# A change to a kernel

A Trainium2 kernel in raw Bass for eight cores. Each change is traced through the code before it is run; then its result is given, and at the end why.

## The inputs

From the reference program:

~~~python
kernel_name = 'mk_macaron_d1_jaxref_1024_02a5f0'
def setup_inputs(seed: int = 0):
    np.random.seed(seed)
    _w = jnp.asarray
    def _L0_attn_setup():
        import jax, jax.numpy as jnp
        import numpy as np
        D_MODEL = 1024
        N_HEADS = 16
        HEAD_DIM = D_MODEL // N_HEADS
        key = jax.random.key(seed)
        ks = jax.random.split(key, 9)
        B, T = (2, 2048)
        s = 1.0 / np.sqrt(D_MODEL)
        x = jax.random.normal(ks[0], (B, T, D_MODEL), dtype=jnp.float32)
        Wq = jax.random.uniform(ks[1], (D_MODEL, D_MODEL), jnp.float32, -s, s)
        bq = jax.random.uniform(ks[2], (D_MODEL,), jnp.float32, -s, s)
        Wk = jax.random.uniform(ks[3], (D_MODEL, D_MODEL), jnp.float32, -s, s)
        bk = jax.random.uniform(ks[4], (D_MODEL,), jnp.float32, -s, s)
        Wv = jax.random.uniform(ks[5], (D_MODEL, D_MODEL), jnp.float32, -s, s)
        bv = jax.random.uniform(ks[6], (D_MODEL,), jnp.float32, -s, s)
        Wp = jax.random.uniform(ks[7], (D_MODEL, D_MODEL), jnp.float32, -s, s)
        bp = jax.random.uniform(ks[8], (D_MODEL,), jnp.float32, -s, s)
        return {'x': x, 'Wq': Wq, 'bq': bq, 'Wk': Wk, 'bk': bk, 'Wv': Wv, 'bv': bv, 'Wp': Wp, 'bp': bp}
    _L0_attn_in = _L0_attn_setup()
    def _L0_ffn_setup():
        import jax, jax.numpy as jnp
        import numpy as np
        E = 8
        K = 2
        D = 1024
        B, N = (4, 4096)
        DC = 512
        key = jax.random.key(seed)
        ks = jax.random.split(key, 6)
        x = jax.random.normal(ks[0], (B, N, D), jnp.float32)
        cond = jax.random.normal(ks[1], (B, N, DC), jnp.float32)
        mask = jnp.ones((B, N), jnp.float32)
        W_shared = jax.random.normal(ks[2], (D, D), jnp.float32) * 0.02
        W_expert = jax.random.normal(ks[3], (D, D), jnp.float32) * 0.02
        W_gate = jax.random.normal(ks[4], (D, E - 1), jnp.float32) * 0.02
        bias = jnp.zeros((D,), jnp.float32)
        return dict(x=x, cond=cond, mask=mask, W_shared=W_shared, W_expert=W_expert, W_gate=W_gate, bias=bias)
    _L0_ffn_in = _L0_ffn_setup()
    _d = {
        "L0_attn_x": _L0_attn_in["x"],
        "L0_attn_Wq": _L0_attn_in["Wq"],
        "L0_attn_bq": _L0_attn_in["bq"],
        "L0_attn_Wk": _L0_attn_in["Wk"],
        "L0_attn_bk": _L0_attn_in["bk"],
        "L0_attn_Wv": _L0_attn_in["Wv"],
        "L0_attn_bv": _L0_attn_in["bv"],
        "L0_attn_Wp": _L0_attn_in["Wp"],
        "L0_attn_bp": _L0_attn_in["bp"],
        "L0_ffn_cond": _L0_ffn_in["cond"],
        "L0_ffn_mask": _L0_ffn_in["mask"],
        "L0_ffn_W_shared": _L0_ffn_in["W_shared"],
        "L0_ffn_W_expert": _L0_ffn_in["W_expert"],
        "L0_ffn_W_gate": _L0_ffn_in["W_gate"],
        "L0_ffn_bias": _L0_ffn_in["bias"],
    }
    _x0 = _d["L0_attn_x"]
    _d["L0_attn_x"] = jax.random.normal(jax.random.fold_in(jax.random.key(seed), 1), (16, 2048, 1024), dtype=_x0.dtype)
    del _x0
    return _d
~~~

## The kernel

This version passes the check below. Parts that the changes do not touch are left out, as marked.

~~~python
import contextlib
import numpy as np
import concourse.bass as bass
import concourse.mybir as mybir
from concourse.bass_utils import run_bass_kernel_spmd
F32 = mybir.dt.float32
BF16 = mybir.dt.bfloat16
AF = mybir.ActivationFunctionType
ALU = mybir.AluOpType
AX = mybir.AxisListType
D = 1024
SEQ = 2048
NSEQ = 2
NCHUNK = 8
NTILE = 32
DCN = 8
HPN = 8
EPS = 1e-5
SCALE = 0.125
BOUND = -0.55 * SCALE
NXA = 6
NXC = 8
NXN = 4
NQK = 4
NST = 6
QUADS_HP = 20
NQUAD = NSEQ * HPN * QUADS_HP
def quad(k):
    hpg, r = divmod(k, QUADS_HP)
    s, hp = divmod(hpg, HPN)
    c = 0
    while r >= 2 * (c + 1):
        r -= 2 * (c + 1)
        c += 1
    return s, hp, c, 2 * r, hpg * 4 + c
def is_first(k):
    return quad(k)[3] == 0
def is_end(k):
    s, hp, c, j, u = quad(k)
    return j == 4 * c + 2
def is_diag(k):
    s, hp, c, j, u = quad(k)
    return j >= 4 * c
def k_off(c, j):
    return max(0, j - 4 * c) * 128
def ffn_order(l, i):
    out = []
    for t in range(4):
        for h in range(2):
            out.append(("f", l, 4 * i + t, h))
        if t:
            out.append(("sx", l, 4 * i + t - 1))
    out.append(("sx", l, 4 * i + 3))
    return out
def qkv_order(i):
    return ([("q", i, hp) for hp in range(HPN)] + [("k", i, hp) for hp in range(HPN)]
            + [("v", 4 * i + t, h) for t in range(4) for h in range(2)])
def a_order():
    parts = [[], []]
    o = parts[0]
# ... lines 61 to 84 left out
    for i in range(1, 9):
        if i == 5:
            o = parts[1]
        x = qkv_order(i - 1)
        aux = {k: [] for k in range(24)}
        if i < 8:
            aux[1].append(("r", 1, i))
            for t in range(4):
                aux[2 + t].append(("a", 1, 4 * i + t))
                aux[6 + t].append(("t", 1, 4 * i + t))
        if i < 7:
            for t in range(4):
                aux[4 + t].append(("ld", 4 * i + 4 + t))
                aux[8 + t].append(("st", 4 * i + 4 + t))
                aux[13 + t].append(("a", 0, 4 * i + 4 + t))
                aux[16 + t].append(("t", 0, 4 * i + 4 + t))
            aux[12].append(("r", 0, i + 1))
            aux[20].append(("ga", 0, i + 1))
            aux[22].append(("gb", 0, i + 1))
        for k, e in enumerate(x):
# ... lines 105 to 109 left out
            if k == 9:
                o.append(("n", 0, i - 1))
            if k == 17:
                o.append(("n", 1, i - 1))
        if i in (4, 8):
            o += [("b1", i // 4 - 1), ("b2", i // 4 - 1)]
        if i < 7:
            o += ffn_order(0, i + 1)
    return parts
def c_order():
    parts = [[], []]
    for i in range(9):
        o = parts[0] if i < 4 else parts[1]
        if i < 8:
            if i in (0, 4):
                o += [("ol", i)] + [("xl", 4 * i + t) for t in range(4)]
            for t in range(4):
                for h in range(2):
                    o.append(("p", 4 * i + t, h))
                    if i and t + h == 1:
                        o.append(("gb" if t else "ga", 1, i - 1))
            if i not in (3, 7):
                o += [("ol", i + 1)]
        rest = [("r", 2, i)] + [("a", 2, 4 * i + t) for t in range(4)] if i < 8 else []
        trs = [("t", 2, 4 * i + t) for t in range(4)] if i < 8 else []
        if i == 8:
            o += [("ga", 1, 7), ("gb", 1, 7)]
        if i:
            for e in ffn_order(1, i - 1):
                o.append(e)
                if e[0] == "f" and rest:
                    o.append(rest.pop(0))
        o += rest + trs
        if i < 7 and i + 1 != 4:
            o += [("xl", 4 * i + 4 + t) for t in range(4)]
    return parts
HEAVY = ("q", "k", "v", "f", "p")
def merge(quads, other, lead, tail):
    out = []
    weight = sum(e[0] in HEAVY for e in other)
    n, done, pos = len(quads) - tail, 0, 0
    while pos < len(other) and done < lead:
        done += other[pos][0] in HEAVY
        out.append(other[pos])
        pos += 1
    base = done
    for m, k in enumerate(quads):
        out.append(("qd", k))
        if k and is_end(k - 1):
            out.append(("oe", quad(k - 1)[4]))
        if k >= 3 and is_end(k - 3):
            out.append(("os", quad(k - 3)[4]))
        if k % QUADS_HP == 1 and (k // QUADS_HP + 1) % HPN:
            out.append(("al", k // QUADS_HP + 1))
        want = min(weight, base + (weight - base) * (m + 1) / n)
        while pos < len(other) and (done < want or other[pos][0] not in HEAVY):
            if other[pos][0] in HEAVY and done + 0.5 > want:
                break
            done += other[pos][0] in HEAVY
            out.append(other[pos])
            pos += 1
        if is_diag(k):
            out.append(("mk", k))
        if k and is_end(k - 1):
            out.append(("bc", quad(k - 1)[4]))
        if pos == len(other) and k // QUADS_HP == HPN - 1 and ("al", HPN) not in out:
            out.append(("al", HPN))
    assert pos == len(other)
    return out
def make_order():
    a0, a1 = a_order()
    c0, c1 = c_order()
    half = NQUAD // 2
    o = a0 + [("al", 0)]
    o += merge(range(half), a1, 6, 12)
    o += merge(range(half, NQUAD), c0, 0, 2)
    last = quad(NQUAD - 1)[4]
    o += [("qd", NQUAD), ("oe", last), ("bc", last), ("os", last)]
    return o + c1
ORDER = make_order()
SHARED = {}
# ... lines 191 to 194 left out
XNUSE = {}
# ... lines 196 to 198 left out
XNENTRY = {v: k for k, v in XNUSE.items()}
def qk_n(i, hp, is_k):
    return 16 * i + 8 * is_k + hp
def build_program():
    nc = bass.Bass("TRN2", target_bir_lowering=False)
    x_in = nc.dram_tensor("x", [NSEQ * SEQ, D], F32, kind="ExternalInput").ap()
    out = nc.dram_tensor("out", [NSEQ * SEQ, D], F32, kind="ExternalOutput").ap()
    wts = nc.dram_tensor("wts", [D, D], F32, kind="ExternalInput").ap()
    wte = nc.dram_tensor("wte", [D, D], F32, kind="ExternalInput").ap()
    wtq = nc.dram_tensor("wtq", [D, D], F32, kind="ExternalInput").ap()
    wtk = nc.dram_tensor("wtk", [D, D], F32, kind="ExternalInput").ap()
    wtv = nc.dram_tensor("wtv", [D, D], F32, kind="ExternalInput").ap()
    wtp = nc.dram_tensor("wtp", [D, D], F32, kind="ExternalInput").ap()
    wg = nc.dram_tensor("wg", [D, 7], F32, kind="ExternalInput").ap()
    b_q = nc.dram_tensor("b_q", [1, D], F32, kind="ExternalInput").ap()
    b_k = nc.dram_tensor("b_k", [1, D], F32, kind="ExternalInput").ap()
    b_v = nc.dram_tensor("b_v", [1, D], F32, kind="ExternalInput").ap()
    b_p = nc.dram_tensor("b_p", [1, D], F32, kind="ExternalInput").ap()
    b_f = nc.dram_tensor("b_f", [1, D], F32, kind="ExternalInput").ap()
    x1d = nc.dram_tensor("x1d", [NTILE, 128, D], F32, kind="Internal").ap()
    qd = nc.dram_tensor("qd", [NSEQ, HPN, 128, SEQ], BF16, kind="Internal").ap()
    kd = nc.dram_tensor("kd", [NSEQ, HPN, 128, SEQ], BF16, kind="Internal").ap()
    vd = nc.dram_tensor("vd", [NSEQ, 16, 128, D], BF16, kind="Internal").ap()
    od = nc.dram_tensor("od", [NSEQ, 4, HPN, 128, 512], BF16, kind="Internal").ap()
    with contextlib.ExitStack() as st:
        def sb(name, shape, dt):
            return st.enter_context(nc.sbuf_tensor(name, shape, dt))
        def sem(name):
            return st.enter_context(nc.semaphore(name))
        WF = sb("WF", [128, DCN, D], BF16)
        WP = sb("WP", [128, DCN, D], BF16)
        WQKV = sb("WQKV", [128, 3, DCN, D], BF16)
        WGT = sb("WGT", [128, DCN, 7], BF16)
        WGS = sb("WGS", [128, DCN, 7], F32)
        BQ = sb("BQ", [128, DCN], F32)
        BK = sb("BK", [128, DCN], F32)
        BV = sb("BV", [128, D], BF16)
        BP = sb("BP", [128, D], BF16)
        BF = sb("BF", [128, D], BF16)
        TRI = sb("TRI", [128, 128], BF16)
        IDE = sb("IDE", [128, 128], BF16)
        ONES = sb("ONES", [128, 128], BF16)
        SEL = sb("SEL", [128, 2, 128], BF16)
        BD = sb("BD", [128, 2, 32], BF16)
        ATT = sb("ATT", [128, 2, 3 * SEQ], BF16)
        PT = sb("PT", [128, 2, 4, 512], BF16)
        OS = sb("OS", [128, 2, 512], F32)
        DSB = sb("DSB", [128, 2, 512], BF16)
        LNR = sb("LNR", [128, 512], F32)
        RR = sb("RR", [128, 2, 512], F32)
        OTT = sb("OTT", [128, 2, 512], BF16)
        XC = sb("XC", [128, NXA, D], F32)
        XN = sb("XN", [128, NXN, D], BF16)
        XT1 = sb("XT1", [128, DCN, 512], BF16)
        XT2 = sb("XT2", [128, 2, DCN, 512], BF16)
        QKS = sb("QKS", [128, NQK, 512], BF16)
        SQ = sb("SQ", [128, 8, 512], BF16)
        VST = sb("VST", [128, 2, D], BF16)
        BNS = sb("BNS", [128, 2, 12], F32)
        MV = sb("MV", [128, 3, 2, 4, 2], F32)
        LV = sb("LV", [128, 3, 4], F32)
        RS = sb("RS", [128, 3, 2, 4], F32)
        GM = sb("GM", [128, 4], F32)
        GD = sb("GD", [128, 4, 8], F32)
        GE = sb("GE", [128, 4, 8], F32)
        G8 = sb("G8", [128, 4, 8], F32)
        GT = sb("GT", [128, 4], F32)
        GR = sb("GR", [128, 4], F32)
        GW = sb("GW", [128, 4, 2], F32)
        GG = sb("GG", [128, 4], F32)
        NQN = sb("NQN", [128, 2, 4], F32)
        NM = sb("NM", [128, 2], F32)
        NV = sb("NV", [128, 1], F32)
        DG = sb("DG", [128, 128], BF16)
        MB = sb("MB", [128, NSEQ, 4, 2], F32)
        PS = st.enter_context(nc.psum_tensor("PS", [128, 8, 512], F32))
        S_BANK, O_BANK, D_BANK, SH_BANK = 0, 4, 5, 6
        OTC = WQKV[:, 0, :, :].rearrange("p c (b f) -> p b c f", b=2)
        XCC = WQKV[:, 1:3, :, :].bitcast(F32).rearrange("p a c f -> p (a c) f").rearrange(
            "p (n m) f -> p n (m f)", n=NXC)
        STG = ATT[:, :, :].bitcast(F32).rearrange("p a f -> p (a f)").rearrange("p (n f) -> p n f", n=NST)
        BST = XT2[:, :, :, :].bitcast(F32).rearrange("p a c f -> p (a c f)").rearrange("p (n f) -> p n f", n=4)
        def xtile(l, n):
            return XC[:, n % NXA, :] if l < 2 else XCC[:, n % NXC, :]
        def sbank(e):
            return PS[:, SH_BANK + SHARED[e][0], :]
# ... lines 285 to 293 left out
        d_v = [sem("d_v%d" % i) for i in range(2)]
        d_al = [sem("d_al%d" % i) for i in range(2)]
        d_os = [sem("d_os%d" % i) for i in range(2)]
        d_ol = [sem("d_ol%d" % i) for i in range(2)]
# ... lines 298 to 300 left out
        p_pv = sem("p_values")
# ... lines 302 to 305 left out
        v_mk = sem("v_mask")
# ... lines 307 to 312 left out
        a_ex = sem("a_exp")
# ... lines 314 to 317 left out
        def filled(e, entry):
            b, m = SHARED[entry]
            e.wait_ge(p_sh[b], m + 1)
        def read_out(e, entry):
            b, m = SHARED[entry]
            e.wait_ge(r_sh[b], m + 1)
        def was_filled(instr, entry):
            instr.then_inc(p_sh[SHARED[entry][0]], 1)
        def was_read(instr, entry):
            instr.then_inc(r_sh[SHARED[entry][0]], 1)
        def diag_units(k):
            full, r = divmod(k, QUADS_HP)
            n = 16 * full
            for kk in range(k - r, k):
                n += 2 * is_diag(kk)
            return n
        def gpsimd_program(e):
            n = 0
            def const(instr):
                nonlocal n
                instr.then_inc(g_c, 1)
                n += 1
                e.wait_ge(g_c, n)
            const(e.memset(TRI[:, :], 0.0))
            const(e.affine_select(out=TRI[:, :], in_=TRI[:, :], compare_op=ALU.is_gt,
                                  fill=1.0, base=0, pattern=[[-1, 128]], channel_multiplier=1))
            const(e.memset(IDE[:, :], 0.0))
            const(e.affine_select(out=IDE[:, :], in_=IDE[:, :], compare_op=ALU.not_equal,
                                  fill=1.0, base=0, pattern=[[-1, 128]], channel_multiplier=1))
            const(e.memset(ONES[:, :], 1.0))
            const(e.memset(SEL[:, :, :], 0.0))
            const(e.memset(SEL[0:64, 0, 0:64], 1.0 / 32))
            const(e.memset(SEL[64:128, 0, 64:128], 1.0 / 32))
            const(e.memset(SEL[0:32, 1, 0:64], 1.0 / 32))
            const(e.memset(SEL[64:96, 1, 64:128], 1.0 / 32))
            const(e.memset(BD[:, :, :], 0.0))
            for b in range(2):
                const(e.memset(BD[0:64, b, 2 * b:2 * b + 1], 1.0))
                const(e.memset(BD[64:128, b, 2 * b + 1:2 * b + 2], 1.0))
            const(e.memset(GE[:, :, :], 0.0))
            assert n == G_CONST
            done = 0
            for en in ORDER:
                if en[0] == "a" and en[1] != 1:
                    l, m = en[1], en[2]
                    e.wait_ge(v_c, V_CONST)
                    e.wait_ge(v_a[l], m + 1)
                    x = xtile(l, m)
                    e.tensor_tensor(x, x, BF[:, :], ALU.add).then_inc(g_b[l], 1)
                elif en[0] == "xl":
                    m = en[1]
                    e.wait_ge(d_xc[m % NXC], 16 * (m // NXC + 1))
                    x = xtile(2, m)
                    e.tensor_tensor(x, x, BP[:, :], ALU.add).then_inc(g_b[1], 1)
                elif en[0] in ("q", "k"):
                    m = qk_n(en[1], en[2], en[0] == "k")
                    read_out(e, en)
                    if m >= 8:
                        filled(e, ("n", (m // 8 - 1) % 2, (m // 8 - 1) // 2))
                    q = QKS[:, m % NQK, :]
                    e.tensor_tensor(SQ[:, m % 8, :], q, q, ALU.mult).then_inc(g_sq, 1)
                elif en[0] == "bc":
                    u = en[1]
                    e.wait_ge(a_rc, u + 1)
                    e.wait_ge(v_oe, u + 1)
                    if u >= 2:
                        e.wait_ge(d_os[u % 2], 16 * (u // 2))
                    e.tensor_tensor(OTT[:, u % 2, :], OS[:, u % 2, :], RR[:, u % 2, :],
                                    ALU.mult).then_inc(g_ot, 1)
        G_CONST = 16
        V_CONST = 3
        def sync_program(e):
# ... lines 390 to 396 left out
            for en in ORDER:
# ... lines 398 to 433 left out
                elif en[0] == "v" and en[2] == 1:
# ... lines 435 to 437 left out
                    e.dma_start(out=vd[m // 16, m % 16], in_=VST[:, m % 2, :]).then_inc(d_v[m % 2], 16)
                elif en[0] == "al":
                    hpg = en[1]
                    s, hp = divmod(hpg, HPN)
                    if hp == 0:
                        last = qk_n(4 * s + 3, HPN - 1, 1)
                        for b in range(NQK):
                            e.wait_ge(d_qk[b], 16 * ((last - b) // NQK + 1))
                        for b in range(2):
                            e.wait_ge(d_v[b], 16 * 8 * (s + 1))
                    if hpg == 0:
                        e.wait_ge(a_wc, 32)
                    if hpg >= 2:
                        e.wait_ge(p_pv, QUADS_HP * (hpg - 1))
                    a = ATT[:, hpg % 2, :]
                    e.dma_start(out=a[:, 0:SEQ], in_=qd[s, hp]).then_inc(d_al[hpg % 2], 16)
                    e.dma_start(out=a[:, SEQ:2 * SEQ], in_=kd[s, hp]).then_inc(d_al[hpg % 2], 16)
                    e.dma_start(out=a[:, 2 * SEQ:3 * SEQ].rearrange("p (j f) -> p j f", j=16),
                                in_=vd[s, :, :, hp * 128:(hp + 1) * 128].rearrange(
                                    "j p f -> p j f")).then_inc(d_al[hpg % 2], 16)
                elif en[0] == "os":
                    u = en[1]
                    hpg, c = divmod(u, 4)
                    s, hp = divmod(hpg, HPN)
                    e.wait_ge(g_ot, u + 1)
                    e.dma_start(out=od[s, c, hp], in_=OTT[:, u % 2, :]).then_inc(d_os[u % 2], 16)
                elif en[0] == "ol":
                    i = en[1]
                    s, c = divmod(i, 4)
                    u = (s * HPN + HPN - 1) * 4 + c
# ... lines 468 to 472 left out
                    e.dma_start(out=OTC[:, i % 2, :, :],
                                in_=od[s, c].rearrange("h p f -> p h f")).then_inc(d_ol[i % 2], 16)
# ... lines 475 to 483 left out
        def tensor_program(e):
            e.wait_ge(g_c, G_CONST)
            e.wait_ge(v_c, V_CONST)
            def bank_free(en):
                b, m = SHARED[en]
                if m:
                    e.wait_ge(r_sh[b], m)
            def scores(k):
                s, hp, c, j, u = quad(k)
                a = ATT[:, (s * HPN + hp) % 2, :]
                if k % QUADS_HP == 0:
                    hpg = s * HPN + hp
                    e.wait_ge(d_al[hpg % 2], 48 * (hpg // 2 + 1))
                for m in range(2):
                    off = k_off(c, j + m)
                    if k:
                        e.wait_ge(a_ex, 2 * (k - 1) + m + 1)
                    for h in range(2):
                        i = e.matmul(PS[:, S_BANK + 2 * m + h, off:512],
                                     a[64 * h:64 * h + 64, SEQ + (j + m) * 128:SEQ + (j + m + 1) * 128],
                                     a[64 * h:64 * h + 64, c * 512 + off:(c + 1) * 512],
                                     start=True, stop=True)
                    i.then_inc(p_qk, 1)
            def values(k):
                s, hp, c, j, u = quad(k)
                end = 4 * c + 3
                a = ATT[:, (s * HPN + hp) % 2, :]
                e.wait_ge(a_ex, 2 * k + 2)
                if is_diag(k):
                    e.wait_ge(v_mk, diag_units(k) + 2)
                if j == 0 and u:
                    e.wait_ge(v_oe, u)
                for m in range(2):
                    off = k_off(c, j + m)
                    v = 2 * SEQ + (j + m) * 128
                    for h in range(2):
                        e.matmul(PS[64 * h:64 * h + 64, O_BANK, off:512],
                                 a[:, v + 64 * h:v + 64 * h + 64], PT[:, k % 2, 2 * m + h, off:512],
                                 start=(j + m == 0), stop=(j + m == end))
                for m in range(2):
                    off = k_off(c, j + m)
                    for h in range(2):
                        g = 2 * h + (m if c else 0)
                        i = e.matmul(PS[32 * g:32 * g + 32, D_BANK, off:512], ONES[:, 0:32],
                                     PT[:, k % 2, 2 * m + h, off:512],
                                     start=(j == 0 and (m == 0 or c > 0)),
                                     stop=(j + m >= end - (1 if c else 0)))
                i.then_inc(p_pv, 1)
            for en in ORDER:
                kind = en[0]
                if kind == "qd":
# ... lines 535 to 537 left out
                    if k:
                        values(k - 1)
# ... lines 540 to 608 left out
                elif kind == "bc":
# ... lines 610 to 612 left out
                    was_filled(e.matmul(sbank(en), SEL[:, 0 if u % 4 else 1, :], DSB[:, u % 2, :],
# ... lines 614 to 626 left out
        def vector_program(e):
            nch = 0
            def step(instr):
                nonlocal nch
                instr.then_inc(v_ch, 1)
                nch += 1
                e.wait_ge(v_ch, nch)
            def stats(l, n):
                i, t = divmod(n, 4)
                x = xtile(l, n)
                e.bn_stats(BNS[:, n % 2, 0:6], x[:, 0:512])
                step(e.bn_stats(BNS[:, n % 2, 6:12], x[:, 512:1024]))
                e.bn_aggr(MV[:, l, i % 2, t, :], BNS[:, n % 2, :]).then_inc(v_s[l], 1)
# ... lines 640 to 645 left out
            for en in ORDER:
# ... lines 647 to 728 left out
                elif kind == "n":
                    w, i = en[1], en[2]
                    filled(e, en)
                    was_read(e.reduce_max(NQN[:, w, i % 4:i % 4 + 1], sbank(en), axis=AX.X), en)
                elif kind == "b1":
                    read_out(e, ("n", 1, 4 * en[1] + 3))
                    step(e.tensor_reduce(NM[:, :], NQN[:, :, :], axis=AX.X, op=ALU.max))
                    step(e.tensor_scalar(NV[:, :], NM[:, 0:1], NM[:, 1:2], BOUND, ALU.add, ALU.mult))
                    e.tensor_scalar(DG[:, :], IDE[:, :], NV[:, 0:1], None, ALU.mult).then_inc(v_dg, 1)
                elif kind == "b2":
                    s = en[1]
                    filled(e, en)
                    i = e.tensor_reduce(MB[:, s, :, :],
# ... lines 742 to 744 left out
                elif kind == "mk":
                    k = en[1]
                    s, hp, c, j, u = quad(k)
                    for m in range(2):
                        off = k_off(c, j + m)
                        e.wait_ge(a_ex, 2 * k + m + 1)
                        p = PT[:, k % 2, 2 * m:2 * m + 2, off:off + 128]
                        e.tensor_tensor(p, p, TRI[:, :].unsqueeze(1).broadcast_to([128, 2, 128]),
                                        ALU.mult).then_inc(v_mk, 1)
                elif kind == "oe":
                    u = en[1]
                    k = (u // 4) * QUADS_HP + (2, 6, 12, 20)[u % 4]
                    e.wait_ge(p_pv, k)
# ... lines 758 to 771 left out
        def scalar_program(e):
            nch = 0
            for en in ORDER:
# ... lines 775 to 792 left out
                elif kind == "qd" and en[1] < NQUAD:
                    k = en[1]
                    s, hp, c, j, u = quad(k)
                    if k == 0 or k == NQUAD // 2:
                        read_out(e, ("b2", s))
                    for m in range(2):
                        off = k_off(c, j + m)
                        e.wait_ge(p_qk, 2 * k + m + 1)
                        if k >= 2:
                            e.wait_ge(p_pv, k - 1)
                        e.activation(PT[:, k % 2, 2 * m:2 * m + 2, off:512],
                                     PS[:, S_BANK + 2 * m:S_BANK + 2 * m + 2, off:512], AF.Exp,
                                     bias=MB[:, s, hp % 4, hp // 4:hp // 4 + 1], scale=SCALE).then_inc(a_ex, 1)
# ... lines 806 to 815 left out
        EPSC = EPS
# ... lines 817 to 823 left out
_NC_CACHE = {}
def _get_nc():
    if "nc" not in _NC_CACHE:
        _NC_CACHE["nc"] = build_program()
    return _NC_CACHE["nc"]
# ... lines 829 to 848 left out
    return np.concatenate(outs, axis=0)
def kernel(**inputs):
    return run_sharded(inputs["L0_attn_x"], inputs)
~~~

## The check

Each version is built for the chip and then run in the instruction-level simulator with its race detector on. The run must end, and the outputs must be finite and agree with the reference within bounds. A version can fail by a data race, a semaphore race, a deadlock, NaN or inf, wrong values, a read of memory that it has not written, or a refusal by the build. The simulator fills memory that was never written with NaN and refuses most reads of bytes that still belong to an earlier tile.

## Change 1, to the kernel above

~~~diff
--- before.py
+++ after.py
@@ -23,24 +23,29 @@
 NXN = 4
 NQK = 4
 NST = 6
-QUADS_HP = 20
-NQUAD = NSEQ * HPN * QUADS_HP
-def quad(k):
-    hpg, r = divmod(k, QUADS_HP)
-    s, hp = divmod(hpg, HPN)
-    c = 0
-    while r >= 2 * (c + 1):
-        r -= 2 * (c + 1)
-        c += 1
-    return s, hp, c, 2 * r, hpg * 4 + c
-def is_first(k):
-    return quad(k)[3] == 0
+QUADS = [(i // 4, i % 4, hp, j, i * HPN + hp) for i in range(NCHUNK) for hp in range(HPN)
+         for j in range(0, 4 * (i % 4) + 4, 2)]
+NQUAD = len(QUADS)
+NUNIT = NCHUNK * HPN
+START = [0] * (NUNIT + 1)
+DIAG = [0] * (NQUAD + 1)
+for _k, _q in enumerate(QUADS):
+    START[_q[4] + 1] = _k + 1
+    DIAG[_k + 1] = DIAG[_k] + 2 * (_q[3] >= 4 * _q[1])
+LAG = 2
+RING = 10240
+LOC, PRED = [], []
+for _u in range(NUNIT):
+    _size = 512 + 1024 * (_u // HPN % 4 + 1)
+    _pos = LOC[-1][1] if LOC else 0
+    if _pos + _size > RING:
+        _pos = 0
+    LOC.append((_pos, _pos + _size))
+    PRED.append(max([-1, _u - 4] + PRED[-1:] + [v for v in range(_u) if LOC[v][0] < _pos + _size and _pos < LOC[v][1]]))
 def is_end(k):
-    s, hp, c, j, u = quad(k)
-    return j == 4 * c + 2
+    return 0 <= k < NQUAD and k + 1 == START[QUADS[k][4] + 1]
 def is_diag(k):
-    s, hp, c, j, u = quad(k)
-    return j >= 4 * c
+    return 0 <= k < NQUAD and DIAG[k + 1] > DIAG[k]
 def k_off(c, j):
     return max(0, j - 4 * c) * 128
 def ffn_order(l, i):
@@ -56,8 +61,7 @@
     return ([("q", i, hp) for hp in range(HPN)] + [("k", i, hp) for hp in range(HPN)]
             + [("v", 4 * i + t, h) for t in range(4) for h in range(2)])
 def a_order():
-    parts = [[], []]
-    o = parts[0]
+    o = []
     o += [("ld", n) for n in range(4)]
     o += [("wl", j) for j in range(NST)]
     o += [("st", n) for n in range(4)] + [("r", 0, 0)] + [("a", 0, n) for n in range(4)]
@@ -82,110 +86,130 @@
         if e[0] == "f":
             j = cast.pop(0)
             o += [("wc", j), ("wl", j + NST)]
-    for i in range(1, 9):
-        if i == 5:
-            o = parts[1]
-        x = qkv_order(i - 1)
+    for i in range(NCHUNK):
         aux = {k: [] for k in range(24)}
-        if i < 8:
-            aux[1].append(("r", 1, i))
+        if i < 7:
+            aux[1].append(("r", 1, i + 1))
             for t in range(4):
-                aux[2 + t].append(("a", 1, 4 * i + t))
-                aux[6 + t].append(("t", 1, 4 * i + t))
-        if i < 7:
+                aux[2 + t].append(("a", 1, 4 * i + 4 + t))
+                aux[6 + t].append(("t", 1, 4 * i + 4 + t))
+        if i < 6:
             for t in range(4):
-                aux[4 + t].append(("ld", 4 * i + 4 + t))
-                aux[8 + t].append(("st", 4 * i + 4 + t))
-                aux[13 + t].append(("a", 0, 4 * i + 4 + t))
-                aux[16 + t].append(("t", 0, 4 * i + 4 + t))
-            aux[12].append(("r", 0, i + 1))
-            aux[20].append(("ga", 0, i + 1))
-            aux[22].append(("gb", 0, i + 1))
-        for k, e in enumerate(x):
+                aux[4 + t].append(("ld", 4 * i + 8 + t))
+                aux[8 + t].append(("st", 4 * i + 8 + t))
+                aux[13 + t].append(("a", 0, 4 * i + 8 + t))
+                aux[16 + t].append(("t", 0, 4 * i + 8 + t))
+            aux[12].append(("r", 0, i + 2))
+            aux[20].append(("ga", 0, i + 2))
+            aux[22].append(("gb", 0, i + 2))
+        for k, e in enumerate(qkv_order(i)):
             o.append(e)
             if cast:
                 j = cast.pop(0)
                 o += [("wc", j), ("wl", j + NST)]
             o += aux[k]
             if k == 9:
-                o.append(("n", 0, i - 1))
+                o.append(("n", 0, i))
             if k == 17:
-                o.append(("n", 1, i - 1))
-        if i in (4, 8):
-            o += [("b1", i // 4 - 1), ("b2", i // 4 - 1)]
+                o.append(("n", 1, i))
+            if k == 19:
+                o.append(("b1", i))
+            if k == 21:
+                o.append(("b2", i))
+        if i < 6:
+            o += ffn_order(0, i + 2)
+    return o
+def c_order():
+    o = []
+    for i in range(NCHUNK):
+        before, after = [], []
+        if i == 0:
+            o += [("xl", t) for t in range(4)]
+        if i:
+            f = ffn_order(1, i - 1)
+            half = len(f) // 2 if i == 7 else 0
+            before, after = f[:half], f[half:]
+            if i == 7:
+                before = [("ga", 1, 6), ("gb", 1, 6)] + before
+        if i in (0, 7):
+            o += [("ol", i)]
+        o += before
+        for t in range(4):
+            for h in range(2):
+                o.append(("p", 4 * i + t, h))
+                if 0 < i < 7 and t + h == 1:
+                    o.append(("gb" if t else "ga", 1, i - 1))
+        if i < 6:
+            o += [("ol", i + 1)]
+        rest = [("r", 2, i)] + [("a", 2, 4 * i + t) for t in range(4)]
+        for e in after:
+            o.append(e)
+            if e[0] == "f" and rest:
+                o.append(rest.pop(0))
+        o += rest + [("t", 2, 4 * i + t) for t in range(4)]
         if i < 7:
-            o += ffn_order(0, i + 1)
-    return parts
-def c_order():
-    parts = [[], []]
-    for i in range(9):
-        o = parts[0] if i < 4 else parts[1]
-        if i < 8:
-            if i in (0, 4):
-                o += [("ol", i)] + [("xl", 4 * i + t) for t in range(4)]
-            for t in range(4):
-                for h in range(2):
-                    o.append(("p", 4 * i + t, h))
-                    if i and t + h == 1:
-                        o.append(("gb" if t else "ga", 1, i - 1))
-            if i not in (3, 7):
-                o += [("ol", i + 1)]
-        rest = [("r", 2, i)] + [("a", 2, 4 * i + t) for t in range(4)] if i < 8 else []
-        trs = [("t", 2, 4 * i + t) for t in range(4)] if i < 8 else []
-        if i == 8:
-            o += [("ga", 1, 7), ("gb", 1, 7)]
-        if i:
-            for e in ffn_order(1, i - 1):
-                o.append(e)
-                if e[0] == "f" and rest:
-                    o.append(rest.pop(0))
-        o += rest + trs
-        if i < 7 and i + 1 != 4:
             o += [("xl", 4 * i + 4 + t) for t in range(4)]
-    return parts
+    return o + [("ga", 1, 7), ("gb", 1, 7)] + ffn_order(1, 7)
 HEAVY = ("q", "k", "v", "f", "p")
-def merge(quads, other, lead, tail):
+def make_order():
+    other = a_order() + c_order()
     out = []
-    weight = sum(e[0] in HEAVY for e in other)
-    n, done, pos = len(quads) - tail, 0, 0
-    while pos < len(other) and done < lead:
-        done += other[pos][0] in HEAVY
-        out.append(other[pos])
-        pos += 1
-    base = done
-    for m, k in enumerate(quads):
+    state = {"k": 0, "avail": 0, "acc": 0.0, "al": 0, "before": 0}
+    def loads():
+        u = state["al"]
+        while u < NUNIT and START[u + 1] <= state["avail"] and START[PRED[u] + 1] <= max(0, state["k"] - LAG):
+            out.append(("al", u))
+            u += 1
+        state["al"] = u
+    def step():
+        k = state["k"]
+        state["k"] += 1
         out.append(("qd", k))
-        if k and is_end(k - 1):
-            out.append(("oe", quad(k - 1)[4]))
-        if k >= 3 and is_end(k - 3):
-            out.append(("os", quad(k - 3)[4]))
-        if k % QUADS_HP == 1 and (k // QUADS_HP + 1) % HPN:
-            out.append(("al", k // QUADS_HP + 1))
-        want = min(weight, base + (weight - base) * (m + 1) / n)
-        while pos < len(other) and (done < want or other[pos][0] not in HEAVY):
-            if other[pos][0] in HEAVY and done + 0.5 > want:
-                break
-            done += other[pos][0] in HEAVY
-            out.append(other[pos])
-            pos += 1
-        if is_diag(k):
-            out.append(("mk", k))
-        if k and is_end(k - 1):
-            out.append(("bc", quad(k - 1)[4]))
-        if pos == len(other) and k // QUADS_HP == HPN - 1 and ("al", HPN) not in out:
-            out.append(("al", HPN))
-    assert pos == len(other)
+        v = k - LAG
+        if is_end(v):
+            out.append(("oe", QUADS[v][4]))
+        if is_diag(k - 1):
+            out.append(("mk", k - 1))
+        loads()
+        return [("bc", QUADS[v][4])] if is_end(v) else []
+    heavy = [e[0] in HEAVY for e in other]
+    first = other.index(("v", 3, 1))
+    end = len(other) - 1
+    left = 24
+    while left:
+        left -= heavy[end]
+        end -= 1
+    total = sum(heavy[first + 1:end + 1])
+    p = hold = 0
+    late = []
+    def flush():
+        nonlocal late
+        out.extend(late)
+        late = [("os", e[1]) for e in late if e[0] == "bc"]
+    for n, e in enumerate(other):
+        if e[0] == "ol":
+            while ("os", HPN * e[1] + HPN - 1) not in out:
+                if not late:
+                    late = step()
+                flush()
+        out.append(e)
+        if e[0] in HEAVY:
+            flush()
+        if e[0] == "v" and e[1] % 4 == 3 and e[2] == 1:
+            state["avail"] = START[HPN * (e[1] // 4) + HPN]
+            loads()
+            hold, state["before"] = 3, START[HPN * (e[1] // 4)]
+        if n > first and heavy[n]:
+            p += 1
+            hold -= 1
+            todo = NQUAD - state["k"]
+            rate = todo / max(1, total - p + 1)
+            state["acc"] = min(state["acc"] + rate, 2.0)
+            while state["acc"] >= 1 and state["k"] < state["avail"] and (
+                    hold <= 0 or state["k"] < state["before"]):
+                state["acc"] -= 1
+                late += step()
     return out
-def make_order():
-    a0, a1 = a_order()
-    c0, c1 = c_order()
-    half = NQUAD // 2
-    o = a0 + [("al", 0)]
-    o += merge(range(half), a1, 6, 12)
-    o += merge(range(half, NQUAD), c0, 0, 2)
-    last = quad(NQUAD - 1)[4]
-    o += [("qd", NQUAD), ("oe", last), ("bc", last), ("os", last)]
-    return o + c1
 ORDER = make_order()
 SHARED = {}
 for _e in ORDER:
@@ -218,8 +242,8 @@
     x1d = nc.dram_tensor("x1d", [NTILE, 128, D], F32, kind="Internal").ap()
     qd = nc.dram_tensor("qd", [NSEQ, HPN, 128, SEQ], BF16, kind="Internal").ap()
     kd = nc.dram_tensor("kd", [NSEQ, HPN, 128, SEQ], BF16, kind="Internal").ap()
-    vd = nc.dram_tensor("vd", [NSEQ, 16, 128, D], BF16, kind="Internal").ap()
-    od = nc.dram_tensor("od", [NSEQ, 4, HPN, 128, 512], BF16, kind="Internal").ap()
+    vd = nc.dram_tensor("vd", [NSEQ, HPN, 128, 16, 128], BF16, kind="Internal").ap()
+    od = nc.dram_tensor("od", [NCHUNK, HPN, 128, 512], BF16, kind="Internal").ap()
     with contextlib.ExitStack() as st:
         def sb(name, shape, dt):
             return st.enter_context(nc.sbuf_tensor(name, shape, dt))
@@ -240,7 +264,7 @@
         ONES = sb("ONES", [128, 128], BF16)
         SEL = sb("SEL", [128, 2, 128], BF16)
         BD = sb("BD", [128, 2, 32], BF16)
-        ATT = sb("ATT", [128, 2, 3 * SEQ], BF16)
+        ATT = sb("ATT", [128, NST * 2 * D], BF16)
         PT = sb("PT", [128, 2, 4, 512], BF16)
         OS = sb("OS", [128, 2, 512], F32)
         DSB = sb("DSB", [128, 2, 512], BF16)
@@ -266,20 +290,30 @@
         GR = sb("GR", [128, 4], F32)
         GW = sb("GW", [128, 4, 2], F32)
         GG = sb("GG", [128, 4], F32)
-        NQN = sb("NQN", [128, 2, 4], F32)
-        NM = sb("NM", [128, 2], F32)
+        NQN = sb("NQN", [128, 2, NCHUNK], F32)
+        NM = sb("NM", [128, 1], F32)
         NV = sb("NV", [128, 1], F32)
         DG = sb("DG", [128, 128], BF16)
-        MB = sb("MB", [128, NSEQ, 4, 2], F32)
+        MB = sb("MB", [128, NCHUNK, 4, 2], F32)
         PS = st.enter_context(nc.psum_tensor("PS", [128, 8, 512], F32))
         S_BANK, O_BANK, D_BANK, SH_BANK = 0, 4, 5, 6
         OTC = WQKV[:, 0, :, :].rearrange("p c (b f) -> p b c f", b=2)
         XCC = WQKV[:, 1:3, :, :].bitcast(F32).rearrange("p a c f -> p (a c) f").rearrange(
             "p (n m) f -> p n (m f)", n=NXC)
-        STG = ATT[:, :, :].bitcast(F32).rearrange("p a f -> p (a f)").rearrange("p (n f) -> p n f", n=NST)
+        STG = ATT[:, :].bitcast(F32).rearrange("p (n f) -> p n f", n=NST)
         BST = XT2[:, :, :, :].bitcast(F32).rearrange("p a c f -> p (a c f)").rearrange("p (n f) -> p n f", n=4)
         def xtile(l, n):
             return XC[:, n % NXA, :] if l < 2 else XCC[:, n % NXC, :]
+        def qtile(u):
+            return ATT[:, LOC[u][0]:LOC[u][0] + 512]
+        def ktile(u):
+            return ATT[:, LOC[u][0] + 512:(LOC[u][0] + LOC[u][1] + 512) // 2]
+        def vtile(u):
+            return ATT[:, (LOC[u][0] + LOC[u][1] + 512) // 2:LOC[u][1]]
+        def ptile(k):
+            if k % 3 < 2:
+                return PT[:, k % 3, :, :]
+            return ATT[:, RING:RING + 2048].rearrange("p (a f) -> p a f", a=4)
         def sbank(e):
             return PS[:, SH_BANK + SHARED[e][0], :]
         g_c = sem("g_const")
@@ -292,7 +326,7 @@
         d_o = [sem("d_o%d" % i) for i in range(NXC)]
         d_qk = [sem("d_qk%d" % i) for i in range(NQK)]
         d_v = [sem("d_v%d" % i) for i in range(2)]
-        d_al = [sem("d_al%d" % i) for i in range(2)]
+        d_al = [sem("d_al%d" % i) for i in range(4)]
         d_os = [sem("d_os%d" % i) for i in range(2)]
         d_ol = [sem("d_ol%d" % i) for i in range(2)]
         p_sh = [sem("p_sh%d" % i) for i in range(2)]
@@ -325,12 +359,6 @@
             instr.then_inc(p_sh[SHARED[entry][0]], 1)
         def was_read(instr, entry):
             instr.then_inc(r_sh[SHARED[entry][0]], 1)
-        def diag_units(k):
-            full, r = divmod(k, QUADS_HP)
-            n = 16 * full
-            for kk in range(k - r, k):
-                n += 2 * is_diag(kk)
-            return n
         def gpsimd_program(e):
             n = 0
             def const(instr):
@@ -435,43 +463,41 @@
                     m = en[1]
                     read_out(e, ("v", m, 0))
                     read_out(e, en)
-                    e.dma_start(out=vd[m // 16, m % 16], in_=VST[:, m % 2, :]).then_inc(d_v[m % 2], 16)
+                    e.dma_start(out=vd[m // 16, :, :, m % 16, :].rearrange("h p f -> p h f"),
+                                in_=VST[:, m % 2, :].rearrange("p (h f) -> p h f", h=HPN)).then_inc(d_v[m % 2], 16)
                 elif en[0] == "al":
-                    hpg = en[1]
-                    s, hp = divmod(hpg, HPN)
+                    u = en[1]
+                    i, hp = divmod(u, HPN)
+                    s, c = divmod(i, 4)
                     if hp == 0:
-                        last = qk_n(4 * s + 3, HPN - 1, 1)
+                        last = qk_n(i, HPN - 1, 1)
                         for b in range(NQK):
                             e.wait_ge(d_qk[b], 16 * ((last - b) // NQK + 1))
                         for b in range(2):
-                            e.wait_ge(d_v[b], 16 * 8 * (s + 1))
-                    if hpg == 0:
+                            e.wait_ge(d_v[b], 16 * 2 * (i + 1))
+                    if u == 0:
                         e.wait_ge(a_wc, 32)
-                    if hpg >= 2:
-                        e.wait_ge(p_pv, QUADS_HP * (hpg - 1))
-                    a = ATT[:, hpg % 2, :]
-                    e.dma_start(out=a[:, 0:SEQ], in_=qd[s, hp]).then_inc(d_al[hpg % 2], 16)
-                    e.dma_start(out=a[:, SEQ:2 * SEQ], in_=kd[s, hp]).then_inc(d_al[hpg % 2], 16)
-                    e.dma_start(out=a[:, 2 * SEQ:3 * SEQ].rearrange("p (j f) -> p j f", j=16),
-                                in_=vd[s, :, :, hp * 128:(hp + 1) * 128].rearrange(
-                                    "j p f -> p j f")).then_inc(d_al[hpg % 2], 16)
+                    if PRED[u] >= 0:
+                        e.wait_ge(p_pv, START[PRED[u] + 1])
+                    w = (c + 1) * 512
+                    e.dma_start(out=qtile(u), in_=qd[s, hp, :, c * 512:w]).then_inc(d_al[u % 4], 16)
+                    e.dma_start(out=ktile(u), in_=kd[s, hp, :, 0:w]).then_inc(d_al[u % 4], 16)
+                    e.dma_start(out=vtile(u).rearrange("p (j f) -> p j f", f=128),
+                                in_=vd[s, hp, :, 0:4 * c + 4, :]).then_inc(d_al[u % 4], 16)
                 elif en[0] == "os":
                     u = en[1]
-                    hpg, c = divmod(u, 4)
-                    s, hp = divmod(hpg, HPN)
                     e.wait_ge(g_ot, u + 1)
-                    e.dma_start(out=od[s, c, hp], in_=OTT[:, u % 2, :]).then_inc(d_os[u % 2], 16)
+                    e.dma_start(out=od[u // HPN, u % HPN], in_=OTT[:, u % 2, :]).then_inc(d_os[u % 2], 16)
                 elif en[0] == "ol":
                     i = en[1]
-                    s, c = divmod(i, 4)
-                    u = (s * HPN + HPN - 1) * 4 + c
+                    u = i * HPN + HPN - 1
                     e.wait_ge(d_os[u % 2], 16 * (u // 2 + 1))
                     e.wait_ge(d_os[(u - 1) % 2], 16 * ((u - 1) // 2 + 1))
                     filled(e, ("v", NTILE - 1, 1))
                     if i >= 2:
                         filled(e, ("p", 4 * (i - 2) + 3, 1))
                     e.dma_start(out=OTC[:, i % 2, :, :],
-                                in_=od[s, c].rearrange("h p f -> p h f")).then_inc(d_ol[i % 2], 16)
+                                in_=od[i].rearrange("h p f -> p h f")).then_inc(d_ol[i % 2], 16)
                 elif en[0] == "xl":
                     m = en[1]
                     filled(e, ("v", NTILE - 1, 1))
@@ -489,43 +515,42 @@
                 if m:
                     e.wait_ge(r_sh[b], m)
             def scores(k):
-                s, hp, c, j, u = quad(k)
-                a = ATT[:, (s * HPN + hp) % 2, :]
-                if k % QUADS_HP == 0:
-                    hpg = s * HPN + hp
-                    e.wait_ge(d_al[hpg % 2], 48 * (hpg // 2 + 1))
+                s, c, hp, j, u = QUADS[k]
+                q, kk = qtile(u), ktile(u)
+                if k == START[u]:
+                    e.wait_ge(d_al[u % 4], 48 * (u // 4 + 1))
                 for m in range(2):
                     off = k_off(c, j + m)
                     if k:
                         e.wait_ge(a_ex, 2 * (k - 1) + m + 1)
                     for h in range(2):
                         i = e.matmul(PS[:, S_BANK + 2 * m + h, off:512],
-                                     a[64 * h:64 * h + 64, SEQ + (j + m) * 128:SEQ + (j + m + 1) * 128],
-                                     a[64 * h:64 * h + 64, c * 512 + off:(c + 1) * 512],
+                                     kk[64 * h:64 * h + 64, (j + m) * 128:(j + m + 1) * 128],
+                                     q[64 * h:64 * h + 64, off:512],
                                      start=True, stop=True)
                     i.then_inc(p_qk, 1)
             def values(k):
-                s, hp, c, j, u = quad(k)
+                s, c, hp, j, u = QUADS[k]
                 end = 4 * c + 3
-                a = ATT[:, (s * HPN + hp) % 2, :]
+                vv = vtile(u)
                 e.wait_ge(a_ex, 2 * k + 2)
                 if is_diag(k):
-                    e.wait_ge(v_mk, diag_units(k) + 2)
+                    e.wait_ge(v_mk, DIAG[k + 1])
                 if j == 0 and u:
                     e.wait_ge(v_oe, u)
                 for m in range(2):
                     off = k_off(c, j + m)
-                    v = 2 * SEQ + (j + m) * 128
+                    v = (j + m) * 128
                     for h in range(2):
                         e.matmul(PS[64 * h:64 * h + 64, O_BANK, off:512],
-                                 a[:, v + 64 * h:v + 64 * h + 64], PT[:, k % 2, 2 * m + h, off:512],
+                                 vv[:, v + 64 * h:v + 64 * h + 64], ptile(k)[:, 2 * m + h, off:512],
                                  start=(j + m == 0), stop=(j + m == end))
                 for m in range(2):
                     off = k_off(c, j + m)
                     for h in range(2):
                         g = 2 * h + (m if c else 0)
                         i = e.matmul(PS[32 * g:32 * g + 32, D_BANK, off:512], ONES[:, 0:32],
-                                     PT[:, k % 2, 2 * m + h, off:512],
+                                     ptile(k)[:, 2 * m + h, off:512],
                                      start=(j == 0 and (m == 0 or c > 0)),
                                      stop=(j + m >= end - (1 if c else 0)))
                 i.then_inc(p_pv, 1)
@@ -535,8 +560,8 @@
                     k = en[1]
                     if k < NQUAD:
                         scores(k)
-                    if k:
-                        values(k - 1)
+                    if LAG <= k < NQUAD + LAG:
+                        values(k - LAG)
                 elif kind == "t":
                     l, n = en[1], en[2]
                     r = XNUSE[("a", l, n)] % NXN
@@ -610,7 +635,7 @@
                     u = en[1]
                     bank_free(en)
                     e.wait_ge(v_oe, u + 1)
-                    was_filled(e.matmul(sbank(en), SEL[:, 0 if u % 4 else 1, :], DSB[:, u % 2, :],
+                    was_filled(e.matmul(sbank(en), SEL[:, 0 if u // HPN % 4 else 1, :], DSB[:, u % 2, :],
                                         start=True, stop=True), en)
                 elif kind == "p":
                     n, h = en[1], en[2]
@@ -729,32 +754,31 @@
                 elif kind == "n":
                     w, i = en[1], en[2]
                     filled(e, en)
-                    was_read(e.reduce_max(NQN[:, w, i % 4:i % 4 + 1], sbank(en), axis=AX.X), en)
+                    was_read(e.reduce_max(NQN[:, w, i:i + 1], sbank(en), axis=AX.X), en)
                 elif kind == "b1":
-                    read_out(e, ("n", 1, 4 * en[1] + 3))
-                    step(e.tensor_reduce(NM[:, :], NQN[:, :, :], axis=AX.X, op=ALU.max))
-                    step(e.tensor_scalar(NV[:, :], NM[:, 0:1], NM[:, 1:2], BOUND, ALU.add, ALU.mult))
+                    i = en[1]
+                    read_out(e, ("n", 1, i))
+                    step(e.tensor_reduce(NM[:, :], NQN[:, 1, i // 4 * 4:i + 1], axis=AX.X, op=ALU.max))
+                    step(e.tensor_scalar(NV[:, :], NQN[:, 0, i:i + 1], NM[:, 0:1], BOUND, ALU.add, ALU.mult))
                     e.tensor_scalar(DG[:, :], IDE[:, :], NV[:, 0:1], None, ALU.mult).then_inc(v_dg, 1)
                 elif kind == "b2":
-                    s = en[1]
                     filled(e, en)
-                    i = e.tensor_reduce(MB[:, s, :, :],
+                    i = e.tensor_reduce(MB[:, en[1], :, :],
                                         sbank(en)[:, 0:128].rearrange("p (a r) -> p a r", r=32)[:, :, 0:4].rearrange(
                                             "p a (b h) -> p a b h", h=2), axis=AX.X, op=ALU.min)
                     was_read(i, en)
                 elif kind == "mk":
                     k = en[1]
-                    s, hp, c, j, u = quad(k)
+                    c, j = QUADS[k][1], QUADS[k][3]
                     for m in range(2):
                         off = k_off(c, j + m)
                         e.wait_ge(a_ex, 2 * k + m + 1)
-                        p = PT[:, k % 2, 2 * m:2 * m + 2, off:off + 128]
+                        p = ptile(k)[:, 2 * m:2 * m + 2, off:off + 128]
                         e.tensor_tensor(p, p, TRI[:, :].unsqueeze(1).broadcast_to([128, 2, 128]),
                                         ALU.mult).then_inc(v_mk, 1)
                 elif kind == "oe":
                     u = en[1]
-                    k = (u // 4) * QUADS_HP + (2, 6, 12, 20)[u % 4]
-                    e.wait_ge(p_pv, k)
+                    e.wait_ge(p_pv, START[u + 1])
                     if u >= 2:
                         e.wait_ge(g_ot, u - 1)
                         filled(e, ("bc", u - 2))
@@ -792,17 +816,17 @@
                     e.activation(GE[:, :, 0:7], GD[:, :, 0:7], AF.Exp).then_inc(a_ge, 1)
                 elif kind == "qd" and en[1] < NQUAD:
                     k = en[1]
-                    s, hp, c, j, u = quad(k)
-                    if k == 0 or k == NQUAD // 2:
-                        read_out(e, ("b2", s))
+                    s, c, hp, j, u = QUADS[k]
+                    if k == START[u // HPN * HPN]:
+                        read_out(e, ("b2", u // HPN))
                     for m in range(2):
                         off = k_off(c, j + m)
                         e.wait_ge(p_qk, 2 * k + m + 1)
-                        if k >= 2:
-                            e.wait_ge(p_pv, k - 1)
-                        e.activation(PT[:, k % 2, 2 * m:2 * m + 2, off:512],
+                        if k > LAG:
+                            e.wait_ge(p_pv, k - LAG)
+                        e.activation(ptile(k)[:, 2 * m:2 * m + 2, off:512],
                                      PS[:, S_BANK + 2 * m:S_BANK + 2 * m + 2, off:512], AF.Exp,
-                                     bias=MB[:, s, hp % 4, hp // 4:hp // 4 + 1], scale=SCALE).then_inc(a_ex, 1)
+                                     bias=MB[:, u // HPN, hp % 4, hp // 4:hp // 4 + 1], scale=SCALE).then_inc(a_ex, 1)
                 elif kind == "bc":
                     u = en[1]
                     filled(e, en)
~~~

### Trace

1. The diff, hunk by hunk.
- Quad table: `QUADS`, `START`, `DIAG`, `LAG = 2`, `RING = 10240`, and `LOC`/`PRED` replace `quad(k)`. The order is now chunk, then head pair.
- `a_order`, `c_order`, `make_order`: one stream, with `qd` interleaved and `al` emitted per unit (64 units) by `loads()`.
- `vd`, `od`: DRAM layouts change.
- `ATT`: now flat `[128, NST * 2 * D]`, and `STG` is re-viewed on it.
- `NQN`, `NM`, `MB`: resized per chunk.
- `qtile`, `ktile`, `vtile`, `ptile`: new views. The third probability slot lies in `ATT[:, RING:RING + 2048]`.
- `d_al`: four semaphores instead of two.
- Sync: the `v` store, `al`, `os` and `ol` change.
- Tensor: `scores` and `values` take the new tiles, and values lag by two. The `SEL` choice in `bc` changes.
- Vector: `n`, `b1`, `b2`, `mk` and `oe` get new indices.
- Scalar: the exp uses `ptile`, the wait `k > LAG` and a per-chunk bias.

2. Quad counts. Unit u = 8i + hp has 2(c+1) quads. START[8] = 16, START[16] = 16 + 32 = 48, START[24] = 48 + 48 = 96. A c=3 unit has 8 quads, so START[25] = 104. `DIAG` adds 2 per quad with j >= 4c, which matches the two `v_mk` increments made by `mk`.

3. Space and tile shapes. `ATT` holds 6 * 2 * 1024 = 12288 elements, the same as 2 * 6144 before. RING + 2048 = 12288, so the third slot fits exactly. For c=0 the size is 1536: q 512, k 512, v 512. For c=3 it is 4608: 512, 2048, 2048. These match the DMA widths `w = (c + 1) * 512` and (4c+4) * 128.

4. Does the third probability slot collide with weight staging? The slot is staging slot 5. The first write there is exp(2), which waits `p_qk`, produced after `scores(0)`, which waits `d_al[0]`. That load follows `e.wait_ge(a_wc, 32)`. The cast and load lines themselves are left out. On the printed waits the exp follows 32 casts.

5. Probability slot reuse. exp(k) waits `p_pv >= k - LAG`, that is, values up to k-3 are done, and slot k % 3 was last read by values(k-3). For k=3 the wait is 1, so values(0) is complete. This is exact.

6. V store and its readers. Each chunk gives each `d_v` parity two stores, so `16 * 2 * (i + 1)` asks for all of them. The transfer writes (p, h, f) for tile m % 16, and the load reads `vd[s, hp, :, 0:4c+4, :]` contiguously. The two layouts agree. Partition is dim 0 on the SBUF side, as the Trainium skill requires for a DMA.

7. Load semaphores. `PRED` includes u-4, so load u-4 was consumed before load u starts on `d_al[u % 4]`. The wait `48 * (u // 4 + 1)` then cannot be met by a mixture of loads.

8. Ring placement, run by hand, with a wrap when pos + size > 10240.
- c=0 (1536): u0 0–1536, u1 to 3072, u2 to 4608, u3 to 6144, u4 to 7680, u5 to 9216. u6 would reach 10752, so it goes to 0–1536. u7 is 1536–3072.
- c=1 (2560): u8 3072–5632, u9 5632–8192. u10 would reach 10752, so 0–2560. u11 2560–5120, u12 5120–7680, u13 7680–10240, u14 0–2560, u15 2560–5120.
- c=2 (3584): u16 5120–8704. u17 wraps to 0–3584. u18 3584–7168. u19 would reach 10752, so 0–3584. After that they alternate: u20 3584–7168, u21 0–3584, u22 3584–7168, u23 0–3584.
- c=3 (4608): u24 starts at 3584 and ends at 8192. u25 would reach 12800, so it takes 0–4608.

9. Does any unit overlap its immediate predecessor? u25 is 0–4608 and u24 is 3584–8192. They share 3584–4608, which is u24's q tile (3584–4096) and the start of its k tile. So `LOC[24][0] < 4608 and 0 < 8192` holds, and PRED[25] = 24. Up to there, the other wraps overlap units at distance two or more; u17 (0–3584) does not meet u16 (5120–8704), for example.

10. What does PRED[25] = 24 mean for the waits? On sync, `e.wait_ge(p_pv, START[PRED[u] + 1])` gives p_pv >= START[25] = 104. `p_pv` rises by one per `values` call, so value 104 needs values(103), the last quad of u24.
On the tensor queue, `qd` k runs `scores(k)` first and then `values(k - LAG)`. values(103) therefore comes in `("qd", 105)`.
But `("qd", 104)` comes before it. There k == START[25], so `scores(104)` runs `e.wait_ge(d_al[u % 4], 48 * (u // 4 + 1))`, which is d_al[1] >= 336. Earlier loads on d_al[1] are u = 1, 5, 9, 13, 17, 21: six loads, 6 * 48 = 288. The missing 48 can come only from the load of u25.

11. Can anything break this circle? At the stall the tensor engine has issued values only through 101 (in `qd` 103), so `p_pv` is at most 102. values(102) also sits behind `scores(104)`. Sync's load of u25 needs 104. Only `values` increments `p_pv`, and the only increments of `d_al[1]` are loads of u % 4 == 1. u29 comes later on the same sync stream.

12. Does `make_order` avoid it by holding quad 104 back? `loads()` requires START[25] = 104 <= k - 2, where state k is already incremented, so `("al", 25)` is emitted only once state k reaches 106, after `("qd", 105)`. The `step()` calls test only `avail` and `hold`, not whether the load was emitted. Nothing withholds `("qd", 104)`. The order confirms the cycle, and even an earlier emission would still have the sync wait for 104.

13. Remaining places, briefly. `scores` still waits `a_ex` of the previous quad before it overwrites its banks. `oe` waits START[u+1], and values of the unit's last quad are in that same `qd`. `mk(k-1)` is emitted one `qd` before values(k-1) needs it. `b1` for chunk i rewrites `DG` after the vector engine itself waited for `b2` of chunk i-1 to be filled. `NQN[:, 1, i // 4 * 4:i + 1]` has been written for those chunks. None of these fails earlier on the printed lines.

14. Weighing. Everything before quad 104 traces clean. At quad 104 the tensor engine waits for a load that waits for a values call queued behind that very wait. It needs no particular timing, so it occurs on every schedule. The forecast is a deadlock in the middle of the first sequence, at the first c=3 unit that wraps.

Verdict before the run: it deadlocks (chance of passing: 3 in 100).

### Result

The version deadlocked.

~~~text
DeadlockException: Deadlock detected!
simulate(): machine quiescent with 5 timeline(s) still parked — deadlock:
  Core 0: ACT waits for PE, PE waits for SP, SP waits for ACT.
  Core 0: ACT is stuck at I-14912 (EventSemaphore, just before kernel.py:827): p_scores (Sem155) is 208 and must be >= 209. PE I-4028 (Matmult, kernel.py:527) would add 1, but comes 3 instructions after I-4025, where PE is stuck; 431 more instructions would add to it.
  Core 0: PE is stuck at I-4025 (EventSemaphore, just before kernel.py:527): d_al1 (Sem144) is 288 and must be >= 336. SP I-17134 (DMACopy, kernel.py:483) would add 16, but comes 3 instructions after I-17131, where SP is stuck; 29 more instructions would add to it.
  Core 0: SP is stuck at I-17131 (EventSemaphore, just before kernel.py:460): r_sh1 (Sem154) is 124 and must be >= 125. ACT I-14926 (Activation, kernel.py:835) would add 1, but comes 14 instructions after I-14912, where ACT is stuck; 167 more instructions would add to it.
  Core 0: DVE is stuck at I-12102 (EventSemaphore, just before kernel.py:746): p_sh1 (Sem152) is 124 and must be >= 125. PE I-4050 (Matmult, kernel.py:607) would add 1, but comes 25 instructions after I-4025, where PE is stuck; 167 more instructions would add to it.
  Core 0: PL is stuck at I-18270 (EventSemaphore, just before kernel.py:406): r_sh1 (Sem154) is 124 and must be >= 125. ACT I-14926 (Activation, kernel.py:835) would add 1, but comes 14 instructions after I-14912, where ACT is stuck; 167 more instructions would add to it.
~~~

## Trying a fix

Steps 9 to 12 found it: PE at `d_al1` 288 of 336 lacks unit 25's load; `p_scores` 208 means `scores(104)` is due. `PRED[56]` = 55 repeats the slip. SP parks earlier, needing a DVE read of a shared bank that PE fills only behind `scores(104)`. Placement must keep neighbours disjoint.

~~~diff
--- before.py
+++ after.py
@@ -41,4 +41,6 @@
     if _pos + _size > RING:
         _pos = 0
+    elif _pos + 2 * _size > RING:
+        _pos = RING - _size
     LOC.append((_pos, _pos + _size))
     PRED.append(max([-1, _u - 4] + PRED[-1:] + [v for v in range(_u) if LOC[v][0] < _pos + _size and _pos < LOC[v][1]]))
~~~

The last unit of a lap now ends at 10240. Unit 24 takes 5632–10240 and unit 25 takes 0–4608; units 55 and 56 take 6656–10240 and 0–4608. Over all 64 units `PRED[u]` is at most u-2, so each load is emitted, and its awaited values call queued, before the unit's first scores. The ring's total is unchanged. The code after quad 104 has not been run yet, and left-out lines there could hide a second fault. Chance of passing: 80 in 100.

The patched version passed the check.

The passing run confirms that loads and scores no longer wait in a circle; the patched version was not run on a chip. The patch cures the fault and gives up only contiguous packing, leaving gaps in the ring. "The last unit of a lap now ends at 10240" is not always true: unit 47 ends at 7680, and unit 48 wraps to 0.

## Why change 1 failed

The rule comes from the code: a queue cannot pass a wait whose increment depends on a later instruction of that queue. Emitting the load earlier would not help, since its own wait stays. Before the change, two fixed halves of `ATT` alternated, and each load from `hpg` 2 on waited for `QUADS_HP * (hpg - 1)`, the end of the head pair two back. These are real waits, so a chip would hang too (not run).

The trace in hindsight. Steps 8 to 12 decided it: the ring by hand, the predecessor of unit 25 and the count at quad 104 all hold. The trace stressed the `p_pv` wait of the load. The run showed SP parked before it, on a shared-bank read by DVE that waits for PE's fill; step 12's late emission leads there, but the link through DVE was not traced. The layout by hand stopped at unit 25, so the same overlap at unit 56 was left for the try to name. Step 4's "32 casts" rests on left-out lines. Step 12 says that the `step()` calls test only `avail` and `hold`; the main loop also tests `acc` and `before`, and the loop for `ol` tests none of these. Neither tests whether the load was emitted, so its conclusion stands. The first run said nothing on quads after 104; the patched version passed the check with them, so nothing lay behind it but the same overlap at unit 56, which the same patch removes.

To carry over. When fixed double-buffer slots become a packed ring of variable-size tiles, lay out every size by hand, each wrap and change of size included. Check that no tile overlaps an earlier tile whose last use the consumer queues behind its wait for the new tile. Here, with values two quads late and at least two quads in each unit, that is the immediate predecessor.
